# A change to a kernel

A Trainium2 kernel in raw Bass. Each change is traced through the code before it is run; then its result is given, and at the end why.

## The inputs

From the reference program:

~~~python
kernel_name = 'mk_gnn_preln_d2_gnn_r8_0fe3b5'
~~~

The reference program's inputs, by name, type and shape:

~~~text
x: float32 [6250, 64]
src: int32 [200000]
dst: int32 [200000]
edge_attr_64: float32 [200000, 64]
edge_weight: float32 [200000]
L0_gnn_W: float32 [64, 64]
L0_gnn_b: float32 [64]
L1_gnn_W_msg: float32 [128, 64]
L1_gnn_b_msg: float32 [64]
L1_gnn_W_upd: float32 [64, 64]
L1_gnn_b_upd: float32 [64]
L1_gnn_eps: float32 [1]
~~~

## The kernel

This version passes the check below. Parts that the changes do not touch are left out, as marked.

~~~python
import concourse.bass as bass
from concourse import mybir
from contextlib import ExitStack
def two_layer_gnn(
    nc: bass.Bass,
    x: bass.AP,
    src: bass.AP,
    dst: bass.AP,
    edge_attr: bass.AP,
    edge_weight: bass.AP,
    W0: bass.AP,
    b0: bass.AP,
    W_msg: bass.AP,
    b_msg: bass.AP,
    W_upd: bass.AP,
    b_upd: bass.AP,
    eps: bass.AP,
    out: bass.AP,
):
# ... lines 20 to 27 left out
    AX = mybir.AxisListType
    N, D = x.shape
    E = src.shape[0]
    P = 128
    PN = 125
    KN = 5
    CHUNK = PN * KN
    NC = N // CHUNK
    assert NC * CHUNK == N
    J = 8
    G = P * J
    SLOTS = 4
    NG = -(-E // G)
    NG = -(-NG // SLOTS) * SLOTS
    BODIES = NG // SLOTS
    LAST = NG - 1
    assert (NG - 1) * G < E <= NG * G
    TWICE = NG * G - E
    assert TWICE % J == 0
    WIN = 128
    MAXW = -(-N // WIN)
    DA = D + 1
    HALF = (P, NG - P)
    LN_EPS = 1e-5
    DEG_EPS = 1e-6
    NK = NC * KN
    JG = J - 1
    SPLIT = 3
    PAIRS = NG // 2
    PE2 = 2 * P
    h0_table = nc.dram_tensor("h0_table", (N, D), fp32, kind="Internal").ap()
    p1_table = nc.dram_tensor("p1_table", (N, D), fp32, kind="Internal").ap()
    last_src = nc.dram_tensor("last_src", (NG, P), u16, kind="Internal").ap()
    x_view = x.rearrange("(c p k) d -> p c (k d)", p=PN, k=KN)
# ... lines 62 to 69 stand in the diff
            return ctx.enter_context(nc.sbuf_tensor(name, shape, dt))
        def sem(name):
            return ctx.enter_context(nc.semaphore(name))
        ident = sb("ident", [P, P])
        iota_i = sb("iota_i", [P, WIN], i32)
# ... lines 75 to 85 stand in the diff
        src_bc = sb("src_bc", [PN, 2, PE2], u16)
        src_off = sb("src_off", [PN, PE2], i16)
        pick = sb("pick", [P, 2, NK, PE2], bf16)
        flat_f = pick[:, :, :, :].rearrange("p a b e -> p (a b e)").bitcast(fp32)
        flat_i = pick[:, :, :, :].rearrange("p a b e -> p (a b e)").bitcast(i32)
        def prep(flat, n):
            return flat[:, n * 2 * G:(n + 1) * 2 * G].rearrange("p (h e) -> p h e", h=2)
        src_raw, dst_raw = prep(flat_i, 0), prep(flat_i, 1)
        src_f, dst_f, w_raw = prep(flat_f, 2), prep(flat_f, 3), prep(flat_f, 4)
        src_last = sb("src_last", [P, 2, P], u16)
        src_tab = sb("src_tab", [P, NG * J], i32)
        dw_tab = sb("dw_tab", [P, NG, 2, J])
        stat = sb("stat", [P, 2, 4])
        stat_i = sb("stat_i", [P, 2, 1], i32)
        row_f = sb("row_f", [1, 3, NG])
        minus_row = sb("minus_row", [1, NG])
        row_i = sb("row_i", [1, NG, 4], i32)
# ... lines 103 to 113 stand in the diff
        eT = sb("eT", [P, J // 2 * P])
        pre = sb("pre", [P, 2, J * D])
        msg = sb("msg", [P, 2, J * D])
        dw = sb("dw", [P, 2, 2, J])
        onehot = sb("onehot", [P, 2, J, WIN])
        tick = sb("tick", [1, SLOTS])
        ps = ctx.enter_context(nc.psum_tensor("ps", [P, 8, 512], fp32))
        psW = [ps[:, 0, 0:WIN], ps[:, 7, 0:WIN]]
# ... lines 122 to 132 stand in the diff
        s_const = sem("constants_ready")
        s_zero = sem("buffers_set")
        s_identf = sem("identity_step")
        s_dvm = sem("edge_table_step")
        s_srcf = sem("src_is_float")
        s_dstf = sem("dst_is_float")
        s_tr = sem("edge_array_transposed")
        s_srct = sem("src_table_part")
        s_dwt = sem("target_weight_table_part")
# ... lines 142 to 145 left out
        s_tables = sem("edge_tables_ready")
        s_ln = sem("layer_norm_step")
        s_sub = [sem("centred0"), sem("centred1")]
        s_sq = [sem("squared0"), sem("squared1")]
# ... lines 150 to 161 stand in the diff
        s_bc = [[sem(f"src_broadcast{n}_{i}") for i in range(2)] for n in range(2)]
        s_off = [sem("src_offset0_ready"), sem("src_offset1_ready")]
        s_pick = [sem("pick0_ready"), sem("pick1_ready")]
        s_picked = [sem("picked0"), sem("picked1")]
        s_prow = [sem("picked_rows0_ready"), sem("picked_rows1_ready")]
        s_hi = [sem("high_part0"), sem("high_part1")]
        s_rest = [sem("rest_part0"), sem("rest_part1")]
        s_mid = [sem("middle_part0"), sem("middle_part1")]
        s_parts = [sem("parts0_ready"), sem("parts1_ready")]
        s_tab = sem("table1_multiplied")
        s_tabc = sem("table1_copied")
# ... lines 173 to 189 left out
        s_msg = sem("message_ready")
        s_fin_mm = sem("update_multiplied")
        s_fin_g = sem("update_gelu")
# ... lines 193 to 207 stand in the diff
                             a[P * G:LAST * G].rearrange("(r e) -> r e", e=G)).then_inc(loaded, 16)
                sp.dma_start(to[HALF[1] - 1:HALF[1], 1, :],
                             a[E - G:E].rearrange("(r e) -> r e", e=G)).then_inc(loaded, 16)
            load_edges(src_raw, src, s_src)
            load_edges(dst_raw, dst, s_dst)
            load_edges(w_raw, edge_weight, s_wt)
# ... lines 214 to 238 stand in the diff
                sp.dma_start(ea[:, s, :], v).then_inc(s_ea[s], 16)
            for s in range(SLOTS):
                load_ea(s, s)
            def next_bc(layer, b, s):
                sp.wait_ge(s_pick[layer], 2 * b + (s // 2 + 2))
                load_bc(layer, 2 * b + (s // 2 + 3), (s // 2 + 1) % 2)
            sp.wait_ge(s_pick[0], 1)
            load_bc(0, 2, 0)
            with sp.Fori(0, BODIES - 2) as b:
# ... lines 248 to 250 left out
            sp.wait_ge(s_pick[0], PAIRS)
            for i in range(2):
# ... lines 253 to 261 stand in the diff
                    load_ea((b + 1) * SLOTS + s, s)
                    if s % 2 == 0:
                        next_bc(1, b, s)
            for s in range(SLOTS):
                sp.wait_ge(s_et, (BODIES - 2) * SLOTS + s + 1)
# ... lines 267 to 269 left out
            for c in range(0, NC, 2):
                sp.wait_ge(s_fin, c + 2)
                sp.dma_start(out_view[:, c:c + 2, :], h_sb[:, c:c + 2, :]).then_inc(s_out, 16)
            sp.wait_ge(s_out, NC // 2 * 16)
        @block.gpsimd
        def _(pool):
            nc.gpsimd.memset(ident[:, :], 0.0).then_inc(s_identf, 1)
            pool.wait_ge(s_identf, 1)
            nc.gpsimd.affine_select(out=ident[:, :], in_=ident[:, :], compare_op=ALU.not_equal, fill=1.0,
                                    base=0, pattern=[[-1, P]], channel_multiplier=1).then_inc(s_const, 1)
            nc.gpsimd.iota(iota_i[:, :], pattern=[[1, WIN]], base=0, channel_multiplier=0).then_inc(s_const, 1)
# ... lines 281 to 295 stand in the diff
                            nc.gpsimd.indirect_dma_start(
                                out=rows[:, s, j, 0:D], out_offset=None, in_=table[:, :],
                                in_offset=bass.IndirectOffsetOnAxis(ap=idx[:, s, j:j + 1].bitcast(u32), axis=0),
                            ).then_inc(s_gat[s], 16)
        @block.scalar
# ... lines 301 to 347 stand in the diff
                    copy_idx((b + 1) * SLOTS + s, s)
# ... lines 349 to 368 stand in the diff
                act.wait_ge(s_used[s], b + (1 + BODIES + 1))
                act.wait_ge(s_done, b * SLOTS + (s + 1))
# ... lines 371 to 377 left out
            for c in range(NC):
                act.wait_ge(s_fin_mm, c + 1)
# ... lines 380 to 386 stand in the diff
                for j in range(J):
                    last = nc.tensor.transpose(to[:, j // 4, (j % 4) * P:(j % 4) * P + r],
                                               v[:, j, :], ident[0:r, 0:r])
                last.then_inc(s_tr, 1)
            pe.wait_ge(s_srcf, 1)
            turn(src_f, 0, psR[0])
            turn(src_f, 1, psR[1])
            pe.wait_ge(s_stats, 1)
            for half in range(2):
                r = HALF[half]
                for q in range(2):
                    last = nc.tensor.transpose(psS[0:1, q * 256 + half * P:q * 256 + half * P + r],
                                               stat[0:r, half, q * 3:q * 3 + 1], ident[0:r, 0:r])
            last.then_inc(s_stat_t, 1)
            pe.wait_ge(s_dstf, 1)
            pe.wait_ge(s_srct, 1)
            turn(dst_f, 0, psR[0])
            pe.wait_ge(s_srct, 2)
            turn(dst_f, 1, psR[1])
            pe.wait_ge(s_rowf, 1)
            nc.tensor.matmul(psS[:, 0:NG], ones_row[:, :], row_f[:, 0, :],
                             start=True, stop=True).then_inc(s_base_ps, 1)
            pe.wait_ge(s_wt, 48)
            for half in range(2):
                pe.wait_ge(s_dwt, half + 1)
                turn(w_raw, half, psR[half])
            def gather(layer, b, s, shift):
                g = b * SLOTS + (s + shift)
                pair = 2 * b + (s + shift) // 2
                at = (s + shift) % 2 * P
# ... lines 417 to 419 left out
                for n in range(NK):
                    last = nc.tensor.matmul(psG[(s + shift) % 2], pick[0:PN, (s + shift) // 2 % 2, n, at:at + P], parts[:, n, :],
                                            start=(n == 0), stop=(n == NK - 1))
                last.then_inc(s_picked[layer], 1)
            def windows(layer, b, s, lhs, width):
# ... lines 425 to 427 left out
                def product(done):
                    for j in range(J):
                        last = nc.tensor.matmul(psW[s % 2][0:width, :], lhs(j), onehot[:, s % 2, j, :],
                                                start=(j == 0), stop=(j == J - 1))
                    last.then_inc(done[layer], 1)
                product(s_win)
                count = pe.value_load(row_i[0:1, bass.ds(g, 1), 1], min_val=1, max_val=MAXW)
                with pe.If(count > 1):
                    before = pe.value_load(row_i[0:1, bass.ds(g, 1), 2], min_val=0, max_val=MAXW * NG)
                    with pe.Fori(0, count - 1) as i:
# ... lines 438 to 444 stand in the diff
                    if not (last_body and s == SLOTS - 1):
                        gather(0, b, s, 1)
                    pe.wait_ge(s_gat[s], (b + 1) * (16 * JG))
                    pe.wait_ge(s_prow[0], b * SLOTS + (s + 2))
                    windows(0, b, s, lambda j, s=s: rows[:, s, j, :], DA)
            with pe.Fori(0, BODIES - 1) as b:
                first(b, False)
            first(BODIES - 1, True)
# ... lines 453 to 486 stand in the diff
                slot = (s + shift) % SLOTS
                g = b * SLOTS + (s + shift)
# ... lines 489 to 491 left out
                for q in range(J // 2):
                    last = nc.tensor.transpose(psT[:, q * P:(q + 1) * P], ea[:, slot, q * P:(q + 1) * P],
                                               ident[:, :])
                last.then_inc(s_et, 1)
            def edge_product(b, s, shift):
# ... lines 497 to 499 left out
                    pe.wait_ge(s_used[s], b + (1 + BODIES + 1))
                for q in range(J // 2):
# ... lines 502 to 510 stand in the diff
                for s in range(SLOTS):
                    if not (last_body and s == SLOTS - 1):
# ... lines 513 to 520 left out
            pe.wait_ge(s_done, NG + 2)
            pe.wait_ge(s_ones, 1)
            pe.wait_ge(s_acc[1], NG + 2)
# ... lines 524 to 530 stand in the diff
            def meta(ins):
                at[0] += 1
                ins.then_inc(s_dvm, 1)
                dve.wait_ge(s_dvm, at[0])
            def step(ins):
                at[1] += 1
# ... lines 537 to 574 stand in the diff
                r = HALF[half]
                nc.vector.tensor_reduce(stat[0:r, half, 0:1], dst_f[0:r, half, :], AX.X, ALU.min)
                meta(nc.vector.tensor_reduce(stat[0:r, half, 1:2], dst_f[0:r, half, :], AX.X, ALU.max))
                meta(nc.vector.tensor_tensor(stat[0:r, half, 2:3], stat[0:r, half, 1:2], stat[0:r, half, 0:1],
                                             ALU.subtract))
                meta(nc.vector.tensor_copy(stat_i[0:r, half, :], stat[0:r, half, 2:3]))
                meta(nc.vector.tensor_scalar(stat_i[0:r, half, :], stat_i[0:r, half, :], 7, None,
# ... lines 582 to 596 stand in the diff
            nc.vector.tensor_tensor_scan(row_f[:, 2, :], row_f[:, 1, :], minus_row[:, :], 0.0,
                                         ALU.add, ALU.add).then_inc(s_rowf, 1)
            dve.wait_ge(s_rowf, 1)
# ... lines 600 to 615 stand in the diff
                        last = nc.vector.tensor_scalar(onehot[:, par, j, :], iota[:, :], dw[:, par, 0, j:j + 1],
                                                       dw[:, par, 1, j:j + 1], ALU.is_equal, ALU.mult)
                    else:
                        last = nc.vector.tensor_scalar(onehot[:, par, j, :], iota[:, :], dw[:, par, 0, j:j + 1],
                                                       None, ALU.is_equal)
                last.then_inc(done, 1)
            def first_onehots(layer, b, s, shift):
                g = b * SLOTS + (s + shift)
                par = (s + shift) % 2
                nc.vector.tensor_copy(dw[:, par, :, :], dw_tab[:, bass.ds(g, 1), :, :].rearrange(
# ... lines 626 to 641 stand in the diff
                                        ALU.subtract).then_inc(s_off[layer], 1)
                dve.wait_ge(s_off[layer], q + 1)
            def pick_half(layer, i, half):
                for n in range(half * NK // 2, (half + 1) * NK // 2):
                    last = nc.vector.tensor_scalar(pick[0:PN, i, n, :], src_off[:, :],
                                                   float(n // KN * CHUNK + n % KN), None, ALU.is_equal)
                if half == 1:
                    last.then_inc(s_pick[layer], 1)
            def next_pick(layer, b, s):
                if s % 2:
                    dve.wait_ge(s_picked[layer], b * SLOTS + (s + 1))
                    offsets(layer, (s + 3) // 2 % 2, (b + (s + 3) // 4 + 1) * 16, 2 * b + (s + 3) // 2)
# ... lines 654 to 663 stand in the diff
            def picked_rows(layer, b, s, shift):
                slot = (s + shift) % SLOTS
                dve.wait_ge(s_picked[layer], b * SLOTS + (s + shift + 1))
                nc.vector.tensor_reduce(rows[:, slot, JG, 0:D], psG[slot % 2].rearrange("p (q d) -> p d q", q=SPLIT),
                                        AX.X, ALU.add).then_inc(s_prow[layer], 1)
# ... lines 669 to 673 left out
            def sums(layer, b, s, width, base, count):
# ... lines 675 to 678 left out
                to = sums_sb[0:width, bass.ds(base, WIN)]
                nc.vector.tensor_tensor(to, to, psW[par][0:width, :], ALU.add).then_inc(s_acc[layer], 1)
                with dve.If(count > 1):
                    before = dve.value_load(row_i[0:1, bass.ds(g, 1), 2], min_val=0, max_val=MAXW * NG)
                    dve.wait_ge(s_acc[layer], b * SLOTS + (s + 3))
                    dve.sem_inc(s_passed, 1)
                    with dve.Fori(0, count - 1) as i:
# ... lines 686 to 691 left out
                        at_node = nc.s_assert_within(base + i * WIN + WIN, 0, N - 1, skip_runtime_bounds_check_because=(
                            "a group has just enough windows to reach its greatest target, which is below N"))
                        to = sums_sb[0:width, bass.ds(at_node, WIN)]
# ... lines 695 to 704 stand in the diff
                for s in range(SLOTS):
                    if not (last_body and s == SLOTS - 1):
# ... lines 707 to 743 stand in the diff
                dve.wait_ge(s_em, g + 1)
                dve.wait_ge(s_gat[slot], BODIES * 16 * JG + (b + (s + shift) // SLOTS + 1) * (16 * JG))
                dve.wait_ge(s_prow[1], g + 2)
                dve.wait_ge(s_msg, g + 1)
                nc.vector.tensor_tensor(pre[:, slot % 2, :].rearrange("p (j d) -> p j d", d=D),
                                        psM.rearrange("p (j d) -> p j d", d=D), rows[:, slot, :, 0:D],
                                        ALU.add).then_inc(s_used[slot], 1)
# ... lines 751 to 753 left out
            def second(b, last_body):
                for s in range(SLOTS):
                    if not (last_body and s == SLOTS - 1):
                        first_onehots(1, b, s, 1)
                    if not last_body or s == 0:
                        next_pick(1, b, s)
                    base, count = windows_of(b, s)
                    if not (last_body and s == SLOTS - 1):
                        picked_rows(1, b, s, 1)
                        message_sum(b, s, 1)
                    sums(1, b, s, D, base, count)
# ... lines 765 to 767 left out
            for c in range(NC):
                dve.wait_ge(s_fin_g, c + 1)
                nc.vector.tensor_tensor(h_sb[:, c, :], h_sb[:, c, :], x_sb[:, c, :], ALU.add).then_inc(s_fin, 1)
# ... lines 771 to 773 left out
def kernel(**inputs):
# ... lines 775 to 784 left out
    for i, (shape, dtype) in enumerate(_OUTS):
# ... lines 786 to 791 left out
~~~

## The check

Each version is built for the chip and then run in the instruction-level simulator with its race detector on. The run must end, and the outputs must be finite and agree with the reference within bounds. A version can fail by a data race, a semaphore race, a deadlock, NaN or inf, wrong values, a read of memory that it has not written, or a refusal by the build. The simulator fills memory that was never written with NaN and refuses most reads of bytes that still belong to an earlier tile.

## Change 1, to the kernel above

~~~diff
--- before.py
+++ after.py
@@ -62,8 +62,14 @@
     out_view = out.rearrange("(c p k) d -> p c (k d)", p=PN, k=KN)
     h0_view = h0_table.rearrange("(c p k) d -> p c (k d)", p=PN, k=KN)
     p1_view = p1_table.rearrange("(c p k) d -> p c (k d)", p=PN, k=KN)
-    PARTS = 2
-    PC = NC // PARTS
+    UC = 2
+    UNITS = NC // UC
+    UN = UC * KN
+    UQ = UN // 2
+    UD = UN * D
+    BANK = 512
+    assert UC * UNITS == NC and UQ == 5
+    CONSTS = 7
     ctx = ExitStack()
     with ctx:
         def sb(name, shape, dt=fp32):
@@ -75,11 +81,12 @@
         iota = sb("iota", [P, WIN])
         ones_row = sb("ones_row", [1, P])
         W0_sb = sb("W0_sb", [DA, DA])
-        W1a_sb = sb("W1a_sb", [DA, D])
+        W1a_sb = sb("W1a_sb", [P, P])
+        bm_bc = sb("bm_bc", [PN, D])
         W1b_sb = sb("W1b_sb", [P, P])
         Wu_sb = sb("Wu_sb", [DA, D])
-        eps_sb = sb("eps_sb", [D, 1])
-        scale1 = sb("scale1", [D, 1])
+        eps_sb = sb("eps_sb", [P, 1])
+        scale1 = sb("scale1", [P, 1])
         node_i = sb("node_i", [PN, 1], i32)
         node_f = sb("node_f", [PN, 1])
         parts = sb("parts", [PN, NK, SPLIT * D], bf16)
@@ -103,11 +110,11 @@
         base_bc = sb("base_bc", [P, NG])
         x_sb = sb("x_sb", [PN, NC, KN * D])
         h_sb = sb("h_sb", [PN, NC, KN * D])
-        sq = sb("sq", [PN, PC, KN * D])
+        sq = sb("sq", [PN, 2, UC, KN * D])
         ln_m = sb("ln_m", [PN, 6, NK])
-        deg = sb("deg", [PN, 2, KN])
+        deg = sb("deg", [PN, 2, UC, KN])
         sums_sb = sb("sums_sb", [DA, N + WIN])
-        hT = sb("hT", [DA, 2, KN * PN])
+        hT = sb("hT", [P, 2, UQ * PN])
         idx = sb("idx", [P, SLOTS, J], i32)
         rows = sb("rows", [P, SLOTS, J, DA])
         ea = sb("ea", [P, SLOTS, J * D])
@@ -122,11 +129,14 @@
         psT = ps[:, 1, :]
         psM = ps[:, 2, :]
         psR = [ps[:, 3:5, :], ps[:, 5:7, :]]
+        psU = [ps[:, 1 + 2 * i:3 + 2 * i, :] for i in range(2)]
         psN = [ps[:, 1 + i, :] for i in range(2)]
+        psH = ps[:, 5:7, :]
+        psP = [ps[:, 0, :], ps[:, 7, :]]
         psS = ps[:, 7, :]
         psG = [ps[:, 3 + i, 0:SPLIT * D] for i in range(2)]
         s_w = sem("weights_loaded")
-        s_x = sem("x_loaded")
+        s_x = [sem(f"x_loaded{u}") for u in range(UNITS)]
         s_src = sem("src_loaded")
         s_dst = sem("dst_loaded")
         s_wt = sem("edge_weight_loaded")
@@ -150,12 +160,13 @@
         s_var = [sem("variance0_ready"), sem("variance1_ready")]
         s_std = [sem("std0_ready"), sem("std1_ready")]
         s_h = [sem("h0_ready"), sem("h1_ready")]
-        s_tabw = [[sem(f"table{n}_written{i}") for i in range(PARTS)] for n in range(2)]
+        s_tabw = [sem(f"table{n}_written") for n in range(2)]
         s_agg = sem("sums0_multiplied")
         s_x1 = sem("x1_ready")
         s_ht = sem("h1_transposed")
         s_htc = sem("h1_T_copied")
-        s_seed = sem("sums_seeded")
+        s_seed = [sem("even_sums_seeded"), sem("odd_sums_seeded")]
+        s_scale = sem("scale_ready")
         s_ones = sem("sums_row_of_ones")
         s_last = sem("last_sources_ready")
         s_lastw = sem("last_sources_written")
@@ -193,15 +204,23 @@
         s_fin = sem("update_added")
         s_out = sem("out_written")
         block = ctx.enter_context(nc.Block())
-        def part(t, n):
-            return t[:, n * PC:(n + 1) * PC, :]
+        def unit(t, u):
+            return t[:, u * UC:(u + 1) * UC, :]
+        def rows3(t):
+            return t.rearrange("p c (k d) -> p (c k) d", d=D)
+        def split_to(u):
+            return parts[:, u * UN:(u + 1) * UN, :]
+        def nodes_of(n):
+            c, k = n // KN, n % KN
+            return sums_sb[0:D, c * CHUNK:(c + 1) * CHUNK].rearrange("f (p k) -> f k p", k=KN)[:, k, :]
         @block.sync
         def _(sp):
             for one in (*s_used, *s_prow):
                 sp.sem_inc(one, 1)
             for one in (s_msg, s_done, *s_acc):
                 sp.sem_inc(one, 2)
-            sp.dma_start(x_sb[:, :, :], x_view).then_inc(s_x, 16)
+            for u in range(UNITS):
+                sp.dma_start(unit(x_sb, u), unit(x_view, u)).then_inc(s_x[u], 16)
             def load_edges(to, a, loaded):
                 sp.dma_start(to[:, 0, :], a[0:P * G].rearrange("(r e) -> r e", e=G)).then_inc(loaded, 16)
                 sp.dma_start(to[0:HALF[1] - 1, 1, :],
@@ -214,25 +233,25 @@
             def load_bc(layer, q, i):
                 v = last_src.rearrange("g e -> (g e)")[bass.ds(q * PE2, PE2)].rearrange("(a n) -> a n", a=1)
                 sp.dma_start(src_bc[:, i, :], v.to_broadcast([PN, PE2])).then_inc(s_bc[layer][i], 16)
-            for n in range(PARTS):
-                sp.wait_ge(s_h[0], n + 1)
-                sp.dma_start(part(h0_view, n), part(h_sb, n)).then_inc(s_tabw[0][n], 16)
+            for u in range(UNITS):
+                sp.wait_ge(s_h[0], u + 1)
+                sp.dma_start(unit(h0_view, u), unit(h_sb, u)).then_inc(s_tabw[0], 16)
             sp.wait_ge(s_last, 1)
             sp.dma_start(last_src[0:P, :], src_last[:, 0, :]).then_inc(s_lastw, 16)
             sp.dma_start(last_src[P:NG, :], src_last[0:HALF[1], 1, :]).then_inc(s_lastw, 16)
             sp.wait_ge(s_lastw, 32)
             for i in range(2):
                 load_bc(0, i, i)
-            sp.wait_ge(s_const, 6)
+            sp.wait_ge(s_const, CONSTS)
             sp.dma_start(W0_sb[0:D, 0:D], W0).then_inc(s_w, 16)
             sp.dma_start(W0_sb[D:DA, 0:D], b0.rearrange("(a n) -> a n", a=1)).then_inc(s_w, 16)
-            sp.dma_start(W1a_sb[0:D, :], W_msg[0:D, :]).then_inc(s_w, 16)
-            sp.dma_start(W1a_sb[D:DA, :], b_msg.rearrange("(a n) -> a n", a=1)).then_inc(s_w, 16)
+            sp.dma_start(bm_bc[:, :], b_msg.rearrange("(a n) -> a n", a=1).to_broadcast([PN, D])).then_inc(s_w, 16)
             for h in range(2):
+                sp.dma_start(W1a_sb[h * D:(h + 1) * D, h * D:(h + 1) * D], W_msg[0:D, :]).then_inc(s_w, 16)
                 sp.dma_start(W1b_sb[h * D:(h + 1) * D, h * D:(h + 1) * D], W_msg[D:2 * D, :]).then_inc(s_w, 16)
             sp.dma_start(Wu_sb[0:D, :], W_upd).then_inc(s_w, 16)
             sp.dma_start(Wu_sb[D:DA, :], b_upd.rearrange("(a n) -> a n", a=1)).then_inc(s_w, 16)
-            sp.dma_start(eps_sb[:, :], eps.rearrange("(a n) -> a n", a=1).to_broadcast([D, 1])).then_inc(s_w, 16)
+            sp.dma_start(eps_sb[:, :], eps.rearrange("(a n) -> a n", a=1).to_broadcast([P, 1])).then_inc(s_w, 16)
             def load_ea(g, s):
                 at = E - G if isinstance(g, int) and g == LAST else g * G
                 v = edge_attr[bass.ds(at, G), :].rearrange("(p j) d -> p (j d)", j=J)
@@ -253,9 +272,9 @@
                 load_bc(1, i, i)
             sp.wait_ge(s_pick[1], 1)
             load_bc(1, 2, 0)
-            for n in range(PARTS):
-                sp.wait_ge(s_tabc, PC * (n + 1))
-                sp.dma_start(part(p1_view, n), part(h_sb, n)).then_inc(s_tabw[1][n], 16)
+            for u in range(UNITS):
+                sp.wait_ge(s_tabc, u + 1)
+                sp.dma_start(unit(p1_view, u), unit(h_sb, u)).then_inc(s_tabw[1], 16)
             with sp.Fori(0, BODIES - 2) as b:
                 for s in range(SLOTS):
                     sp.wait_ge(s_et, b * SLOTS + (s + 1))
@@ -281,15 +300,21 @@
             nc.gpsimd.memset(rows[:, :, :, D:DA], 1.0).then_inc(s_const, 1)
             nc.gpsimd.iota(node_i[:, :], pattern=[[1, 1]], base=0,
                            channel_multiplier=KN).then_inc(s_const, 1)
+            nc.gpsimd.memset(sums_sb[:, :], 0.0).then_inc(s_zero, 1)
+            pool.wait_ge(s_src, 48)
+            nc.gpsimd.tensor_copy(src_f[:, 0, :], src_raw[:, 0, :])
+            nc.gpsimd.tensor_copy(src_f[0:HALF[1], 1, :], src_raw[0:HALF[1], 1, :]).then_inc(s_srcf, 1)
+            pool.wait_ge(s_dst, 48)
+            nc.gpsimd.tensor_copy(dst_f[:, 0, :], dst_raw[:, 0, :])
+            nc.gpsimd.tensor_copy(dst_f[0:HALF[1], 1, :], dst_raw[0:HALF[1], 1, :]).then_inc(s_dstf, 1)
             for layer, table in ((0, h0_table), (1, p1_table)):
                 if layer == 1:
-                    pool.wait_ge(s_agg, NC)
+                    pool.wait_ge(s_agg, UNITS)
                     nc.gpsimd.memset(sums_sb[D:DA, :], 1.0).then_inc(s_ones, 1)
-                for n in range(PARTS):
-                    pool.wait_ge(s_tabw[layer][n], 16)
+                pool.wait_ge(s_tabw[layer], UNITS * 16)
                 with pool.Fori(layer * BODIES + 1, (layer + 1) * BODIES + 1) as turn:
                     for s in range(SLOTS):
-                        pool.wait_ge(s_const, 6)
+                        pool.wait_ge(s_const, CONSTS)
                         pool.wait_ge(s_idx[s], turn)
                         pool.wait_ge(s_used[s], turn)
                         for j in range(JG):
@@ -301,47 +326,49 @@
         def _(act):
             def copy_idx(g, s):
                 nc.scalar.copy(idx[:, s, :], src_tab[:, bass.ds(g * J, J)]).then_inc(s_idx[s], 1)
-            def norm(layer):
-                for n in range(PARTS):
-                    act.wait_ge(s_sub[layer], n + 1)
-                    if n:
-                        act.wait_ge(s_var[layer], n)
-                    nc.scalar.activation(sq[:, :, :], part(h_sb, n), ACT.Square).then_inc(s_sq[layer], 1)
-                for n in range(PARTS):
-                    at = slice(n * PC * KN, (n + 1) * PC * KN)
-                    act.wait_ge(s_var[layer], n + 1)
-                    nc.scalar.activation(ln_m[:, 3, at], ln_m[:, 2, at], ACT.Sqrt).then_inc(s_std[layer], 1)
-            def split(layer, n):
-                rows_n = h_sb[:, n * PC:(n + 1) * PC, :].rearrange("p c (k d) -> p (c k) d", d=D)
-                to = parts[:, n * PC * KN:(n + 1) * PC * KN, :]
-                nc.scalar.copy(to[:, :, 0:D], rows_n).then_inc(s_hi[layer], 1)
-                act.wait_ge(s_rest[layer], n + 1)
-                nc.scalar.copy(to[:, :, D:2 * D], sq[:, :, :].rearrange("p c (k d) -> p (c k) d", d=D)).then_inc(
-                    s_mid[layer], 1)
-            norm(0)
+            def square(layer, u):
+                act.wait_ge(s_sub[layer], u + 1)
+                if u >= 2:
+                    act.wait_ge(s_var[layer], u - 1)
+                nc.scalar.activation(sq[:, u % 2, :, :], unit(h_sb, u), ACT.Square).then_inc(s_sq[layer], 1)
+            def root(layer, u):
+                at = slice(u * UN, (u + 1) * UN)
+                act.wait_ge(s_var[layer], u + 1)
+                nc.scalar.activation(ln_m[:, 3, at], ln_m[:, 2, at], ACT.Sqrt).then_inc(s_std[layer], 1)
+            def high(layer, u):
+                nc.scalar.copy(split_to(u)[:, :, 0:D], rows3(unit(h_sb, u))).then_inc(s_hi[layer], 1)
+            def middle(layer, u):
+                act.wait_ge(s_rest[layer], u + 1)
+                nc.scalar.copy(split_to(u)[:, :, D:2 * D], rows3(sq[:, u % 2, :, :])).then_inc(s_mid[layer], 1)
+            def take(first, to, done):
+                for half in range(2):
+                    r = HALF[half]
+                    act.wait_ge(s_tr, first + half + 1)
+                    for m in range(2):
+                        last = nc.scalar.copy(
+                            to[:, 4 * m:4 * m + 4, half * P:half * P + r],
+                            psR[half][:, m, :].rearrange("p (j g) -> p j g", g=P)[:, :, 0:r])
+                    last.then_inc(done, 1)
+            for u in range(UNITS + 1):
+                if u < UNITS:
+                    square(0, u)
+                if u:
+                    root(0, u - 1)
             act.wait_ge(s_src, 48)
-            nc.scalar.copy(src_f[:, 0, :], src_raw[:, 0, :])
-            nc.scalar.copy(src_f[0:HALF[1], 1, :], src_raw[0:HALF[1], 1, :]).then_inc(s_srcf, 1)
             nc.scalar.copy(src_last[:, 0, :], src_raw[:, 0, :].rearrange("r (p j) -> r j p", j=J)[:, JG, :])
             nc.scalar.copy(src_last[0:HALF[1], 1, :],
                            src_raw[0:HALF[1], 1, :].rearrange("r (p j) -> r j p", j=J)[:, JG, :]).then_inc(s_last, 1)
-            act.wait_ge(s_dst, 48)
-            nc.scalar.copy(dst_f[:, 0, :], dst_raw[:, 0, :])
-            nc.scalar.copy(dst_f[0:HALF[1], 1, :], dst_raw[0:HALF[1], 1, :]).then_inc(s_dstf, 1)
-            for half in range(2):
-                r = HALF[half]
-                act.wait_ge(s_tr, half + 1)
-                for m in range(2):
-                    last = nc.scalar.copy(
-                        src_tab[:, :].rearrange("p (g j) -> p j g", j=J)[:, 4 * m:4 * m + 4, half * P:half * P + r],
-                        psR[half % 2][:, m, :].rearrange("p (j g) -> p j g", g=P)[:, :, 0:r])
-                last.then_inc(s_srct, 1)
+            take(0, src_tab[:, :].rearrange("p (g j) -> p j g", j=J), s_srct)
             act.wait_ge(s_srct, 2)
             for s in range(SLOTS):
                 copy_idx(s, s)
-            for n in range(PARTS):
-                act.wait_ge(s_h[0], n + 1)
-                split(0, n)
+            act.wait_ge(s_h[0], UNITS)
+            for u in range(UNITS):
+                high(0, u)
+            take(2, dw_tab[:, :, 0, :].rearrange("p g j -> p j g"), s_dwt)
+            for u in range(UNITS):
+                middle(0, u)
+            take(4, dw_tab[:, :, 1, :].rearrange("p g j -> p j g"), s_dwt)
             with act.Fori(0, BODIES - 1) as b:
                 for s in range(SLOTS):
                     act.wait_ge(s_gat[s], (b + 1) * (16 * JG))
@@ -349,20 +376,33 @@
             for s in range(SLOTS):
                 act.wait_ge(s_gat[s], BODIES * 16 * JG)
                 copy_idx(s, s)
-            norm(1)
-            for c in range(NC):
-                act.wait_ge(s_ht, c + 1)
-                if c >= 2:
-                    act.wait_ge(s_tab, c - 1)
-                    act.wait_ge(s_seed, c - 1)
-                nc.scalar.copy(hT[0:D, c % 2, 0:4 * PN], psR[c % 2][0:D, 0, 0:4 * PN])
-                nc.scalar.copy(hT[0:D, c % 2, 4 * PN:5 * PN], psR[c % 2][0:D, 1, 0:PN]).then_inc(s_htc, 1)
-                act.wait_ge(s_tab, c + 1)
-                nc.scalar.copy(h_sb[:, c, :], psN[c % 2][0:PN, 0:KN * D]).then_inc(s_tabc, 1)
-            act.wait_ge(s_tabc, NC)
+            act.wait_ge(s_scale, 1)
+            for u in range(UNITS + 2):
+                if u >= 2:
+                    v = u - 2
+                    act.wait_ge(s_ht, v + 1)
+                    if v >= 2:
+                        act.wait_ge(s_tab, v - 1)
+                        act.wait_ge(s_seed[0], v - 1)
+                    nc.scalar.copy(hT[:, v % 2, 0:4 * PN], psH[:, 0, 0:4 * PN])
+                    nc.scalar.copy(hT[:, v % 2, 4 * PN:5 * PN], psH[:, 1, 0:PN]).then_inc(s_htc, 1)
+                if u < UNITS:
+                    square(1, u)
+                if 1 <= u <= UNITS:
+                    root(1, u - 1)
+                if u >= 2:
+                    act.wait_ge(s_htc, v + 1)
+                    for q in range(UQ):
+                        last = nc.scalar.activation(nodes_of(v * UN + 2 * q + 1), hT[D:P, v % 2, q * PN:(q + 1) * PN],
+                                                    ACT.Copy, scale=scale1[D:P, 0:1])
+                    last.then_inc(s_seed[1], 1)
             act.wait_ge(s_picked[0], NG)
-            for n in range(PARTS):
-                split(1, n)
+            for u in range(UNITS):
+                act.wait_ge(s_tabc, u + 1)
+                high(1, u)
+                if u:
+                    middle(1, u - 1)
+            middle(1, UNITS - 1)
             def message(b, s):
                 act.wait_ge(s_et, b * SLOTS + (s + 1))
                 nc.scalar.copy(eT[:, :], psT[:, :]).then_inc(s_etc, 1)
@@ -380,7 +420,7 @@
                 nc.scalar.activation(h_sb[:, c, :], psN[c % 2][0:PN, 0:KN * D], ACT.Gelu_apprx_tanh).then_inc(s_fin_g, 1)
         @block.tensor
         def _(pe):
-            pe.wait_ge(s_const, 6)
+            pe.wait_ge(s_const, CONSTS)
             def turn(a, half, to):
                 r = HALF[half]
                 v = a[0:r, half, :].rearrange("r (p j) -> r j p", j=J)
@@ -438,7 +478,7 @@
                         pe.wait_ge(s_more_oh[layer], before + i + 1)
                         product(s_more_win)
             pe.wait_ge(s_tables, 1)
-            pe.wait_ge(s_parts[0], PARTS)
+            pe.wait_ge(s_parts[0], UNITS)
             gather(0, 0, 0, 0)
             def first(b, last_body):
                 for s in range(SLOTS):
@@ -453,34 +493,36 @@
             for s in range(SLOTS):
                 pe.wait_ge(s_used[s], BODIES + 1)
             pe.wait_ge(s_acc[0], NG + 2)
-            pe.wait_ge(s_w, 16 * 9)
-            def sums_product(sums, c, W, width, done):
+            pe.wait_ge(s_w, 16 * 10)
+            def sums_product(sums, c, W, width, to):
                 v = sums[:, c * CHUNK:(c + 1) * CHUNK].rearrange("f (p k) -> f k p", k=KN)
                 for k in range(KN):
-                    last = nc.tensor.matmul(psN[c % 2][0:PN, k * width:(k + 1) * width], v[:, k, :], W,
+                    last = nc.tensor.matmul(to[0:PN, k * width:(k + 1) * width], v[:, k, :], W,
                                             start=True, stop=True)
-                last.then_inc(done, 1)
-            for c in range(NC):
-                if c >= 2:
-                    pe.wait_ge(s_x1, c - 1)
-                sums_product(sums_sb, c, W0_sb[:, :], DA, s_agg)
-            for c in range(NC + 1):
-                if c < NC:
-                    pe.wait_ge(s_h[1], c // PC + 1)
-                    if c >= 2:
-                        pe.wait_ge(s_htc, c - 1)
-                    for k in range(KN):
-                        last = nc.tensor.transpose(psR[c % 2][0:D, k // 4, k % 4 * PN:(k % 4 + 1) * PN],
-                                                   h_sb[:, c, k * D:(k + 1) * D], ident[0:PN, 0:PN])
+                return last
+            for u in range(UNITS + 2):
+                if u < UNITS:
+                    if u >= 2:
+                        pe.wait_ge(s_x1, u - 1)
+                    for i in range(UC):
+                        last = sums_product(sums_sb, u * UC + i, W0_sb[:, :], DA, psU[u % 2][:, i, :])
+                    last.then_inc(s_agg, 1)
+                if u >= 2:
+                    v = u - 2
+                    pe.wait_ge(s_h[1], v + 1)
+                    if v:
+                        pe.wait_ge(s_htc, v)
+                    flat = unit(h_sb, v).rearrange("p c e -> p (c e)")
+                    for q in range(UQ):
+                        last = nc.tensor.transpose(psH[:, q // 4, q % 4 * PN:(q % 4 + 1) * PN],
+                                                   flat[:, q * P:(q + 1) * P], ident[0:PN, 0:PN])
                     last.then_inc(s_ht, 1)
-                if c:
-                    n = c - 1
-                    pe.wait_ge(s_htc, n + 1)
-                    if n >= 2:
-                        pe.wait_ge(s_tabc, n - 1)
-                    for k in range(KN):
-                        last = nc.tensor.matmul(psN[n % 2][0:PN, k * D:(k + 1) * D],
-                                                hT[:, n % 2, k * PN:(k + 1) * PN], W1a_sb[:, :],
+                    pe.wait_ge(s_htc, v + 1)
+                    if v:
+                        pe.wait_ge(s_tabc, v)
+                    for q in range(UQ):
+                        last = nc.tensor.matmul(psP[q // 4][0:PN, q % 4 * P:(q % 4 + 1) * P],
+                                                hT[:, v % 2, q * PN:(q + 1) * PN], W1a_sb[:, :],
                                                 start=True, stop=True)
                     last.then_inc(s_tab, 1)
             def edge_transpose(b, s, shift):
@@ -502,9 +544,9 @@
                     last = nc.tensor.matmul(psM[:, q * P:(q + 1) * P], eT[:, q * P:(q + 1) * P],
                                             W1b_sb[:, :], start=True, stop=True)
                 last.then_inc(s_em, 1)
-            pe.wait_ge(s_tabc, NC)
+            pe.wait_ge(s_tabc, UNITS)
             edge_transpose(0, 0, 0)
-            pe.wait_ge(s_parts[1], PARTS)
+            pe.wait_ge(s_parts[1], UNITS)
             gather(1, 0, 0, 0)
             edge_product(0, 0, 0)
             def second(b, last_body):
@@ -524,7 +566,7 @@
             for c in range(NC):
                 if c >= 2:
                     pe.wait_ge(s_fin_g, c - 1)
-                sums_product(sums_sb, c, Wu_sb[:, :], D, s_fin_mm)
+                sums_product(sums_sb, c, Wu_sb[:, :], D, psN[c % 2]).then_inc(s_fin_mm, 1)
         @block.vector
         def _(dve):
             at = [0, 0]
@@ -537,38 +579,50 @@
                 ins.then_inc(s_ln, 1)
                 dve.wait_ge(s_ln, at[1])
             nc.vector.memset(W1b_sb[:, :], 0.0).then_inc(s_const, 1)
+            nc.vector.memset(W1a_sb[:, :], 0.0).then_inc(s_const, 1)
             step(nc.vector.memset(W0_sb[:, :], 0.0))
             nc.vector.memset(W0_sb[D:DA, D:DA], 1.0)
             nc.vector.memset(ones_row[:, :], 1.0).then_inc(s_const, 1)
-            def k3(t):
-                return t.rearrange("p c (k d) -> p (c k) d", d=D)
-            def layer_norm(layer):
-                def m(q, n):
-                    return ln_m[:, q, n * PC * KN:(n + 1) * PC * KN]
-                def mb(q, n):
-                    return m(q, n).unsqueeze(2).to_broadcast([PN, PC * KN, D])
-                for n in range(PARTS):
-                    step(nc.vector.tensor_reduce(m(0, n), k3(part(x_sb, n)), AX.X, ALU.add))
-                    step(nc.vector.tensor_scalar(m(1, n), m(0, n), 1.0 / D, None, ALU.mult))
-                    nc.vector.tensor_tensor(k3(part(h_sb, n)), k3(part(x_sb, n)), mb(1, n),
-                                            ALU.subtract).then_inc(s_sub[layer], 1)
-                for n in range(PARTS):
-                    dve.wait_ge(s_sq[layer], n + 1)
-                    step(nc.vector.tensor_reduce(m(4, n), k3(sq[:, :, :]), AX.X, ALU.add))
-                    nc.vector.tensor_scalar(m(2, n), m(4, n), 1.0 / D, LN_EPS,
-                                            ALU.mult, ALU.add).then_inc(s_var[layer], 1)
-                for n in range(PARTS):
-                    dve.wait_ge(s_std[layer], n + 1)
-                    step(nc.vector.reciprocal(m(5, n), m(3, n)))
-                    nc.vector.scalar_tensor_tensor(out=k3(part(h_sb, n)), in0=k3(part(h_sb, n)), scalar=0.0,
-                                                   in1=mb(5, n), op0=ALU.max, op1=ALU.mult).then_inc(s_h[layer], 1)
-            dve.wait_ge(s_x, 16)
-            layer_norm(0)
-            dve.wait_ge(s_const, 6)
+            def m(q, u):
+                return ln_m[:, q, u * UN:(u + 1) * UN]
+            def mb(q, u):
+                return m(q, u).unsqueeze(2).to_broadcast([PN, UN, D])
+            def centre(layer, u):
+                step(nc.vector.tensor_reduce(m(0, u), rows3(unit(x_sb, u)), AX.X, ALU.add))
+                step(nc.vector.tensor_scalar(m(1, u), m(0, u), 1.0 / D, None, ALU.mult))
+                nc.vector.tensor_tensor(rows3(unit(h_sb, u)), rows3(unit(x_sb, u)), mb(1, u),
+                                        ALU.subtract).then_inc(s_sub[layer], 1)
+            def variance(layer, u):
+                dve.wait_ge(s_sq[layer], u + 1)
+                step(nc.vector.tensor_reduce(m(4, u), rows3(sq[:, u % 2, :, :]), AX.X, ALU.add))
+                nc.vector.tensor_scalar(m(2, u), m(4, u), 1.0 / D, LN_EPS,
+                                        ALU.mult, ALU.add).then_inc(s_var[layer], 1)
+            def normed(layer, u):
+                dve.wait_ge(s_std[layer], u + 1)
+                step(nc.vector.reciprocal(m(5, u), m(3, u)))
+                nc.vector.scalar_tensor_tensor(out=rows3(unit(h_sb, u)), in0=rows3(unit(h_sb, u)), scalar=0.0,
+                                               in1=mb(5, u), op0=ALU.max, op1=ALU.mult).then_inc(s_h[layer], 1)
+            def rest(layer, u):
+                dve.wait_ge(s_hi[layer], u + 1)
+                if u >= 2:
+                    dve.wait_ge(s_parts[layer], u - 1)
+                nc.vector.tensor_tensor(rows3(sq[:, u % 2, :, :]), rows3(unit(h_sb, u)), split_to(u)[:, :, 0:D],
+                                        ALU.subtract).then_inc(s_rest[layer], 1)
+            def low(layer, u):
+                dve.wait_ge(s_mid[layer], u + 1)
+                nc.vector.tensor_tensor(split_to(u)[:, :, 2 * D:3 * D], rows3(sq[:, u % 2, :, :]),
+                                        split_to(u)[:, :, D:2 * D], ALU.subtract).then_inc(s_parts[layer], 1)
+            for u in range(UNITS + 2):
+                if u < UNITS:
+                    dve.wait_ge(s_x[u], 16)
+                    centre(0, u)
+                if u >= 2:
+                    normed(0, u - 2)
+                if 1 <= u <= UNITS:
+                    variance(0, u - 1)
+            dve.wait_ge(s_const, CONSTS)
             meta(nc.vector.tensor_copy(iota[:, :], iota_i[:, :]))
-            nc.vector.memset(sums_sb[:, :], 0.0).then_inc(s_zero, 1)
             meta(nc.vector.tensor_copy(node_f[:, :], node_i[:, :]))
-            nc.vector.memset(hT[D:DA, :, :], 1.0)
             meta(nc.vector.memset(minus_row[:, :], -1.0))
             dve.wait_ge(s_dstf, 1)
             for half in range(2):
@@ -582,15 +636,6 @@
                                              ALU.logical_shift_right))
                 last = nc.vector.tensor_scalar_add(stat[0:r, half, 3:4], stat_i[0:r, half, :], 1.0)
             last.then_inc(s_stats, 1)
-            def take(first, to):
-                for half in range(2):
-                    r = HALF[half]
-                    dve.wait_ge(s_tr, first + half + 1)
-                    for m in range(2):
-                        last = nc.vector.tensor_copy(
-                            to[:, half * P:half * P + r, 4 * m:4 * m + 4].rearrange("p g j -> p j g"),
-                            psR[half][:, m, :].rearrange("p (j g) -> p j g", g=P)[:, :, 0:r])
-                    last.then_inc(s_dwt, 1)
             dve.wait_ge(s_stat_t, 1)
             meta(nc.vector.tensor_copy(row_f[:, 0:2, :],
                                        psS[0:1, :].rearrange("a (q g) -> a q g", q=2)[:, :, 0:NG]))
@@ -600,16 +645,14 @@
             meta(nc.vector.scalar_tensor_tensor(out=row_f[:, 2, :], in0=row_f[:, 2, :], scalar=1.0,
                                                 in1=row_f[:, 1, :], op0=ALU.add, op1=ALU.subtract))
             meta(nc.vector.tensor_copy(row_i[:, :, 0:3].rearrange("a g q -> a q g"), row_f[:, :, :]))
-            take(2, dw_tab[:, :, 0, :])
+            rest(0, 0)
+            rest(0, 1)
             dve.wait_ge(s_base_ps, 1)
             meta(nc.vector.tensor_copy(base_bc[:, :], psS[:, 0:NG]))
             dve.wait_ge(s_dwt, 2)
             meta(nc.vector.tensor_tensor(dw_tab[:, :, 0, :], dw_tab[:, :, 0, :],
                                          base_bc[:, :].unsqueeze(2).to_broadcast([P, NG, J]), ALU.subtract))
             meta(nc.vector.memset(dw_tab[0:TWICE // J, LAST, 0, :], -1e6))
-            take(4, dw_tab[:, :, 1, :])
-            dve.wait_ge(s_dwt, 4)
-            nc.vector.memset(tick[:, :], 0.0).then_inc(s_tables, 1)
             def onehots(layer, par, done):
                 for j in range(J):
                     if layer == 0:
@@ -626,16 +669,6 @@
                     "p a q j -> p (a q) j")).then_inc(s_dw[layer], 1)
                 dve.wait_ge(s_dw[layer], b * SLOTS + (s + shift + 1))
                 onehots(layer, par, s_oh[layer])
-            def split(layer, n):
-                rows_n = k3(part(h_sb, n))
-                to = parts[:, n * PC * KN:(n + 1) * PC * KN, :]
-                dve.wait_ge(s_hi[layer], n + 1)
-                if n:
-                    dve.wait_ge(s_parts[layer], n)
-                nc.vector.tensor_tensor(k3(sq[:, :, :]), rows_n, to[:, :, 0:D], ALU.subtract).then_inc(s_rest[layer], 1)
-                dve.wait_ge(s_mid[layer], n + 1)
-                nc.vector.tensor_tensor(to[:, :, 2 * D:3 * D], k3(sq[:, :, :]), to[:, :, D:2 * D],
-                                        ALU.subtract).then_inc(s_parts[layer], 1)
             def offsets(layer, i, loaded, q):
                 dve.wait_ge(s_bc[layer][i], loaded)
                 nc.vector.tensor_scalar(src_off[:, :], src_bc[:, i, :], node_f[:, 0:1], None,
@@ -654,10 +687,11 @@
                     pick_half(layer, (s + 3) // 2 % 2, 0)
                 else:
                     pick_half(layer, (s // 2 + 1) % 2, 1)
-            def first_picks(layer):
+            def first_pick(layer):
                 offsets(layer, 0, 16, 0)
                 pick_half(layer, 0, 0)
                 pick_half(layer, 0, 1)
+            def second_pick(layer):
                 dve.wait_ge(s_pick[layer], 1)
                 offsets(layer, 1, 16, 1)
                 pick_half(layer, 1, 0)
@@ -695,10 +729,15 @@
                         nc.vector.tensor_tensor(to, to, psW[par][0:width, :], ALU.add).then_inc(s_more_acc[layer], 1)
                         dve.wait_ge(s_more_acc[layer], k)
                 nc.vector.memset(tick[:, s:s + 1], 0.0).then_inc(s_used[s] if layer == 0 else s_done, 1)
+            for u in range(UNITS):
+                low(0, u)
+                if u + 2 < UNITS:
+                    rest(0, u + 2)
+            first_pick(0)
+            second_pick(0)
+            dve.wait_ge(s_dwt, 4)
+            nc.vector.memset(tick[:, :], 0.0).then_inc(s_tables, 1)
             dve.wait_ge(s_zero, 1)
-            for n in range(PARTS):
-                split(0, n)
-            first_picks(0)
             first_onehots(0, 0, 0, 0)
             picked_rows(0, 0, 0, 0)
             def first(b, last_body):
@@ -707,37 +746,68 @@
                         first_onehots(0, b, s, 1)
                     if not last_body or s == 0:
                         next_pick(0, b, s)
+                    if last_body and s == 1:
+                        dve.wait_ge(s_picked[0], NG - 2)
+                        first_pick(1)
                     base, count = windows_of(b, s)
                     if not (last_body and s == SLOTS - 1):
                         picked_rows(0, b, s, 1)
+                    else:
+                        dve.wait_ge(s_picked[0], NG)
+                        second_pick(1)
                     sums(0, b, s, DA, base, count)
             with dve.Fori(0, BODIES - 1) as b:
                 first(b, False)
             first(BODIES - 1, True)
-            dve.wait_ge(s_picked[0], NG)
-            first_picks(1)
-            for c in range(NC):
-                dve.wait_ge(s_agg, c + 1)
-                agg = psN[c % 2][0:PN, 0:KN * DA].rearrange("p (k f) -> p k f", f=DA)
-                xc = x_sb[:, c, :].rearrange("p (k d) -> p k d", d=D)
-                hc = h_sb[:, c, :].rearrange("p (k d) -> p k d", d=D)
-                step(nc.vector.tensor_scalar_add(deg[:, 0, :], agg[:, :, D], DEG_EPS))
-                step(nc.vector.reciprocal(deg[:, 1, :], deg[:, 0, :]))
-                step(nc.vector.tensor_tensor(hc, agg[:, :, 0:D],
-                                             deg[:, 1, :].unsqueeze(2).to_broadcast([PN, KN, D]), ALU.mult))
-                nc.vector.scalar_tensor_tensor(out=xc, in0=hc, scalar=0.0, in1=xc,
+            def residual(u):
+                dve.wait_ge(s_agg, u + 1)
+                agg = psU[u % 2][0:PN, :, 0:KN * DA].rearrange("p c (k f) -> p c k f", f=DA)
+                xu = unit(x_sb, u).rearrange("p c (k d) -> p c k d", d=D)
+                hu = unit(h_sb, u).rearrange("p c (k d) -> p c k d", d=D)
+                step(nc.vector.tensor_scalar_add(deg[:, 0, :, :], agg[:, :, :, D], DEG_EPS))
+                step(nc.vector.reciprocal(deg[:, 1, :, :], deg[:, 0, :, :]))
+                step(nc.vector.tensor_tensor(hu, agg[:, :, :, 0:D],
+                                             deg[:, 1, :, :].unsqueeze(3).to_broadcast([PN, UC, KN, D]), ALU.mult))
+                nc.vector.scalar_tensor_tensor(out=xu, in0=hu, scalar=0.0, in1=xu,
                                                op0=ALU.max, op1=ALU.add).then_inc(s_x1, 1)
-            dve.wait_ge(s_x1, NC)
-            layer_norm(1)
-            step(nc.vector.tensor_scalar_add(scale1[:, :], eps_sb[:, :], 1.0))
-            for c in range(NC):
-                dve.wait_ge(s_htc, c + 1)
-                v = sums_sb[0:D, c * CHUNK:(c + 1) * CHUNK].rearrange("f (p k) -> f k p", k=KN)
-                nc.vector.tensor_scalar(v, hT[0:D, c % 2, :].rearrange("f (k p) -> f k p", k=KN),
-                                        scale1[:, 0:1], None, ALU.mult).then_inc(s_seed, 1)
-            dve.wait_ge(s_seed, NC)
-            for n in range(PARTS):
-                split(1, n)
+                dve.wait_ge(s_x1, u + 1)
+            def seed(u):
+                dve.wait_ge(s_htc, u + 1)
+                for q in range(UQ):
+                    last = nc.vector.tensor_scalar(nodes_of(u * UN + 2 * q), hT[0:D, u % 2, q * PN:(q + 1) * PN],
+                                                   scale1[0:D, 0:1], None, ALU.mult)
+                last.then_inc(s_seed[0], 1)
+            def table_rows(u):
+                dve.wait_ge(s_tab, u + 1)
+                flat = unit(h_sb, u).rearrange("p c e -> p (c e)")
+                for i, (lo, hi) in enumerate(((0, BANK), (BANK, UD))):
+                    last = nc.vector.tensor_tensor(
+                        flat[:, lo:hi].rearrange("p (t d) -> p t d", d=D),
+                        psP[i][0:PN, 0:hi - lo].rearrange("p (t d) -> p t d", d=D),
+                        bm_bc[:, :].unsqueeze(1).to_broadcast([PN, (hi - lo) // D, D]), ALU.add)
+                last.then_inc(s_tabc, 1)
+            dve.wait_ge(s_w, 16 * 10)
+            nc.vector.tensor_scalar_add(scale1[:, :], eps_sb[:, :], 1.0).then_inc(s_scale, 1)
+            dve.wait_ge(s_scale, 1)
+            for u in range(UNITS + 2):
+                if u < UNITS:
+                    residual(u)
+                    centre(1, u)
+                if 1 <= u <= UNITS:
+                    variance(1, u - 1)
+                if u >= 2:
+                    seed(u - 2)
+                if 1 <= u <= UNITS:
+                    normed(1, u - 1)
+                if u >= 2:
+                    table_rows(u - 2)
+            dve.wait_ge(s_seed[0], UNITS)
+            dve.wait_ge(s_seed[1], UNITS)
+            rest(1, 0)
+            for u in range(UNITS):
+                if u + 1 < UNITS:
+                    rest(1, u + 1)
+                low(1, u)
             def message_sum(b, s, shift):
                 slot = (s + shift) % SLOTS
                 g = b * SLOTS + (s + shift)
~~~

### Trace

1. Hunks in order.
- Constants: `UC`, `UNITS`, `UN` = 10, `UQ` = 5, `UD`, `BANK`, `CONSTS = 7`.
- Buffers: `W1a_sb` becomes [P, P], `bm_bc` is new, `eps_sb`/`scale1` have P rows, and `sq`, `deg` and `hT` are reshaped.
- PSUM names: `psU` (banks 1-2, 3-4), `psH` (5-6), `psP` (0 and 7).
- Semaphores: `s_x` per unit, one `s_tabw` per layer, two `s_seed`, `s_scale`.
- SP: loads and table writes per unit; ten weight DMAs.
- Pool: takes the memset of `sums_sb` and the copies into `src_f` and `dst_f`.
- ACT: layer norm per unit, all `take` calls, half of the seeding.
- PE: the layer-1 head pipelined over units, two node rows per transpose.
- DVE: the same pipeline; `take` is removed; the first picks move ahead of `wait_ge(s_dwt, 4)`; layer 1's first picks move into the last body of `first`.

2. Counts. `s_const` gets four from Pool (affine_select, two iotas, the rows memset) and three from DVE (`W1b_sb`, `W1a_sb`, `ones_row`): 7 = `CONSTS`. `s_w` gets W0, b0, b_msg, two W1a, two W1b, Wu, b_upd and eps: 10, matching `16 * 10`. `s_tabw` is waited on only at its total. All agree.

3. Layer norm of layer 0. DVE trip u runs centre(u), normed(u-2), variance(u-1); ACT trip u runs square(u), root(u-1). At u = 2, square waits for `s_var` 1, from variance(0) on DVE trip 1. Root(1) waits for `s_var` 2, from DVE trip 2, which first needs `s_std` 1 from root(0) on ACT trip 1. On trip UNITS+1 only normed(UNITS-1) remains, fed by root(UNITS-1) on ACT trip UNITS. Is `sq[:, u % 2]` overwritten early? Square(u) waits for `s_var` u-1, posted after the awaited reduction of sq in variance(u-2). No cycle and no overwrite.

4. Edge arrays. Order on PE: `turn(src_f, ...)` gives `s_tr` 1 and 2, `turn(dst_f, ...)` gives 3 and 4, then `pe.wait_ge(s_wt, 48)` and, per half, `pe.wait_ge(s_dwt, half + 1)` and `turn(w_raw, half, psR[half])`, giving 5 and 6.
Order on ACT: `take(0, ...)` waits for `s_tr` 1, 2; highs; `take(2, ...)` waits for 3, 4 and posts `s_dwt` 1, 2; all `middle(0, u)`; then `take(4, ...)` waits for 5, 6 and posts `s_dwt` 3, 4.
psR reuse follows: each w transpose waits for the `s_dwt` that ends ACT's read of that pair of banks.

5. Where does `w_raw` live? `w_raw` is `prep(flat_f, 4)`, over the bytes of `pick`. Each prep array has 2*G = 2048 fp32, which is 8192 bytes per partition, so `w_raw` is at bytes 32768 to 40960. One half of `pick` has NK*256*2 = 512*NK bytes. Whatever NK is, the two halves together cover all of `flat_f`, so `w_raw` on partitions 0-124 is overwritten when both are filled.

6. When does DVE fill them? New order:
`low(0, u)` and `rest(0, u + 2)` over the units, then `first_pick(0)`, `second_pick(0)`, and only then `dve.wait_ge(s_dwt, 4)`.
`pick_half` writes `pick[0:PN, i, n, :]` for every n of its half of the range. Question: does an earlier wait of DVE imply that PE has read `w_raw`?
- `dve.wait_ge(s_dwt, 2)`: ACT has copied the dst transposes, so `s_tr` reached 4. PE's reads of `w_raw` come after that.
- `s_base_ps` comes from the matmul before the w transposes.
- `low` waits for `s_mid` up to UNITS. `middle` runs before `take(4, ...)`, so `s_mid` says nothing of `s_tr` 5 or 6.
- `offsets` waits for `s_bc[0][i]`, posted by SP's broadcast loads. SP waits for `s_h`, `s_last`, `s_lastw`, and for the third broadcast `s_pick`; none derives from the w transposes.
- `second_pick` waits for `s_pick[0]`, which is DVE's own.
The other aliased arrays do close: src and dst reads by PE precede `s_tr` 4, Pool's copies precede `s_srcf` and `s_dstf`, and ACT's read for `src_last` precedes its middles.

7. Does the load of `w_raw` close it? Only PE is printed waiting for `s_wt`, and its later products are not awaited by DVE before the picks. So this path does not order the DMA write into `w_raw` before DVE's pick write. The former code ran `take(4, ...)` on DVE and waited for `s_dwt` 4 before `first_picks(0)`; that ordering has gone with the move. The Trainium skill's architecture overview says that engines run in parallel and synchronise only through semaphores, so DVE's long run of `low` steps orders nothing. This stays open: a read by PE and a write by DVE of the same SBUF bytes.

8. Layer-1 head. PE trip u: product(u) needs `s_x1` u-1; transposes of u-2 need `s_h[1]` u-1, posted on DVE trip u-1. DVE trip u: variance(u-1), seed(u-2) on `s_htc` u-1, normed(u-1), table_rows(u-2). ACT copies `psH` before square(u), root(u-1) and its own seeding. Trips 2, 3 and UNITS+1 show no cycle. `psH` reuse waits for `s_htc` v, `psP` for `s_tabc` v and `psU` for `s_x1` u-1. A product writes 5*DA columns per bank, and `psP[0]` takes four blocks of 128 = 512 columns: one bank each, as the Trainium skill's PSUM page requires.

9. `hT` and seeding. ACT overwrites `hT[:, v % 2]` after `s_tab` v-1 and `s_seed[0]` v-1; its own earlier seeding read was issued before the copy that posts `s_htc` v, and ACT waits for `s_htc` v in the trip between. DVE seeds even node rows and ACT odd ones, so the columns are disjoint. PE's reads of those sums precede through `s_agg`, residual and `s_h`. Closed.

10. Layer 1's early picks. PAIRS is even, so pair PAIRS-2 uses pick half 0 and is finished at `s_picked[0]` = NG-2; that needs the gather for slot 1, issued by PE in trip s = 0. The second wait, NG, needs slot 3's gather, issued in trip s = 2. No cycle.

11. Ranking. The missing order in steps 6 and 7 is in startup, on straight-line code. In time, the middles and lows may usually leave PE finished first, so values might survive; a detector that works from ordering should still report `pick` against `w_raw`. No deadlock or earlier build fault was found. The forecast is a data race between DVE's first pick writes and PE's transposes of `w_raw` (or its load).

Verdict before the run: it fails with a data race (chance of passing: 14 in 100).

### Result

The version failed with a data race.

~~~text
RaceCondition: Single-core race (core 0)
WRITE(pick) without proper synchronization with prior op READ(pick) which is PE instruction #38, but this WRITE is only synchronized with PE instructions through #37.
Prior Instruction I-867 :  PE Matmult wait:S[target_weight_table_part]>=1 out=[dt.float32@ps_set+1536:[[4096, 128], [1, 128]]] in=[dt.float32@ident_set:[[128, 128], [1, 128]], dt.float32@pick_set+8192:[[12800, 128], [8, 128]]] start_tensor_calc=True stop_tensor_calc=True is_transpose=True tile_size=(128, 128) tile_position=(0, 0) 
Current Instruction I-3287 : DVE TensorScalarPtr out=[dt.bfloat16@pick_set+16384:[[25600, 125], [1, 256]]] in=[dt.int16@src_off_set:[[256, 125], [1, 256]], 1254] op0=AluOpType.is_equal reverse0=False op1=AluOpType.bypass reverse1=False apply_transpose=False is_tensor_scalar_addr=False is_scalar_tensor_tensor=False is_tensor_tensor_scan=False negate_second_output=False 
~~~

## Trying a fix

Steps 5 to 7 found this. PE #38 is the first `w_raw` transpose, reading `pick` from byte 32768; the DVE write with constant 1254 is `second_pick(0)` at half 1, n = 14. The wait for `s_dwt` 4 must precede that pick; `first_pick(0)` ends at byte 25600.

~~~diff
--- before.py
+++ after.py
@@ -735,6 +735,6 @@
                     rest(0, u + 2)
             first_pick(0)
+            dve.wait_ge(s_dwt, 4)
             second_pick(0)
-            dve.wait_ge(s_dwt, 4)
             nc.vector.memset(tick[:, :], 0.0).then_inc(s_tables, 1)
             dve.wait_ge(s_zero, 1)
~~~

`s_dwt` 4 follows ACT's wait for `s_tr` 6, so both `w_raw` transposes, and the load that PE awaited, precede the second pick. ACT's middles need only `rest` steps that DVE has already issued, so no cycle appears. The first pick touches only source and target arrays, whose PE reads end by `s_tr` 4. What remains is a fault in the layer-1 head that this race hid; none is visible there. Chance of passing: 84 in 100.

The patched version passed the check.

The pass confirms that ordering the second pick behind `s_dwt` 4 removes the race, and no other fault showed in the simulator; the patched version was not run on a chip. The patch cures the fault. It gives up the overlap of `second_pick(0)` with the w transposes and with ACT's `take(4, ...)` copies. Waiting before `first_pick(0)` would also close it, but would hold back a pick that needs no such wait.

## Why change 1 failed

The deciding rule is in the Trainium skill's architecture overview: engines synchronise only through semaphores, and unsynced access to one memory is a real hazard. Before the change `take(4, ...)` ran on DVE ahead of both picks, so its waits for `s_tr` protected the bytes of `w_raw` as well as the copies. Without that order a chip could transpose pick flags as edge weights (not run).

The trace in hindsight. Steps 5 to 7 decided it and hold: `w_raw` lies in `pick`, and no DVE wait before the picks derives from `s_tr` 5 or 6. The race reported is the one forecast.

Step 11's "DVE's first pick writes" is too wide if it is read as both picks: only `second_pick(0)` reaches `w_raw`. Steps 5 and 6 left the halves undivided, and the try divided them.

Step 11's remark that PE may "usually" finish first is a guess on timing. The load of `w_raw` in step 7 is not named by the message; in the patched version `s_dwt` 4 orders it too, since PE waits for `s_wt` before the transposes that ACT's copies follow. The pass agrees with steps 3, 8, 9 and 10 in the simulator.

To carry over. When a consumer's copy moves to another engine, or a wait moves later, list which buffers the old wait also protected by aliasing, and check in bytes which later write first reaches each.
